# A change to a kernel

A Trainium2 kernel in raw Bass. Each change is traced through the code before it is run; then its result is given, and at the end why.

## The inputs

The reference program's inputs, by name, type and shape:

~~~text
L0_attn_a_x: float32 [16, 256, 128]
L0_attn_a_Wq: float32 [128, 128]
L0_attn_a_bq: float32 [128]
L0_attn_a_Wk: float32 [128, 128]
L0_attn_a_bk: float32 [128]
L0_attn_a_Wv: float32 [128, 128]
L0_attn_a_bv: float32 [128]
L0_attn_b_w_tor: float32 [128, 128]
L0_attn_b_b_tor: float32 [128]
L0_attn_b_in_proj_w: float32 [384, 128]
L0_attn_b_in_proj_b: float32 [384]
L0_attn_b_out_w: float32 [128, 128]
L0_attn_b_out_b: float32 [128]
L0_ffn_Wr: float32 [128, 8]
L0_ffn_Wg: float32 [8, 128, 512]
L0_ffn_Wu: float32 [8, 128, 512]
L0_ffn_Wd: float32 [8, 512, 128]
~~~

## The kernel

This version passes the check below. Parts that the changes do not touch are left out, as marked.

~~~python
from contextlib import ExitStack
import numpy as np
import concourse.bass as bass
from concourse import mybir
F32 = mybir.dt.float32
F32R = mybir.dt.float32r
BF16 = mybir.dt.bfloat16
I32 = mybir.dt.int32
U32 = mybir.dt.uint32
ALU = mybir.AluOpType
ACT = mybir.ActivationFunctionType
X = mybir.AxisListType.X
P = 128
ROWS, POSITIONS, D = 16, 256, 128
TOKENS = ROWS * POSITIONS
TILES = TOKENS // P
HEADS, HD = 16, 8
SCALE = 1.0 / float(np.sqrt(np.float32(HD)))
EPS = 1e-5
BATCH = 4
TB = BATCH * P
BATCHES = TILES // BATCH
SLOTS = 6
STACK = SLOTS * HD
EXPERTS, HIDDEN, TOPK = 8, 512, 2
CHUNKS = HIDDEN // P
DEPTH_SCALE = float(1.0 / np.sqrt(12))
REGION = TOKENS + P
# ... lines 29 to 35 stand in the diff
    c = np.zeros((P, C_END), np.float32)
    p = np.arange(P)
# ... lines 38 to 53 left out
    def __init__(self, sem, per=1):
        self.sem, self.per = sem, per
    def start(self, eng):
        eng.sem_inc(self.sem, 2 * self.per)
    def wait(self, eng, n, part=None):
        eng.wait_ge(self.sem, n * self.per + (2 * self.per + (self.per if part is None else part)))
    def before(self, eng, n, back):
        eng.wait_ge(self.sem, n * self.per + (3 - back) * self.per)
class Chain:
    def __init__(self, sem, eng, per):
        self.sem, self.eng, self.per = sem, eng, per
        self.count = 0
    def item(self, n):
        self.n, self.count = n, 0
# ... lines 68 to 71 left out
    def close(self):
        assert self.count == self.per, (self.count, self.per)
def settle(k, eng):
    eng.sem_inc(k.idle, 1)
def emptied(eng, sem, n, s, per):
    if s >= 2:
        eng.wait_ge(sem, (n - s % 2) * (per // 2))
def loop(eng, step, first, unroll, passes, end):
    for t in range(first):
        step(t, t)
    if passes:
        with eng.Fori(0, passes) as i:
            for v in range(unroll):
                step(i * unroll + (first + v), first + v)
    for t in range(first + unroll * passes, end):
        step(t, t)
class Kernel:
    pass
def allocate(nc, ctx):
    k = Kernel()
    k.nc = nc
    def sb(name, shape, dt=F32):
        return ctx.enter_context(nc.sbuf_tensor(name, shape, dt))
    k.idle = ctx.enter_context(nc.semaphore("idle"))
    k.used = []
    def sem(name):
        k.used.append(nc.alloc_semaphore(name))
        return k.used[-1]
    k.sem = sem
    k.bank = [ctx.enter_context(nc.psum_tensor(f"bank{i}", [P, 512], F32)) for i in range(8)]
    k.stream = sb("stream", [P, TILES, D])
    k.const = sb("const", [P, C_END])
    k.ident = k.const[:, C_IDENT:C_UPPER]
    k.upper = sb("upper", [P, P], BF16)
# ... lines 106 to 116 stand in the diff
    k.norm_x = [sb(f"norm_x{u}", [P, BATCH, D]) for u in range(2)]
    k.stats = [sb(f"stats{u}", [P, BATCH, 6]) for u in range(2)]
    k.moments = [sb(f"moments{u}", [P, BATCH, 2]) for u in range(2)]
    k.rstd = [sb(f"rstd{u}", [P, BATCH]) for u in range(2)]
    k.xT = [sb(f"xT{u}", [P, TB]) for u in range(2)]
# ... lines 122 to 173 stand in the diff
    chain.link(last)
    settle(k, chain.eng)
# ... lines 176 to 182 stand in the diff
        last = nc.vector.tensor_scalar(
            k.norm_x[u][:, t, :], src[:, bass.ds(n * BATCH + t, 1), :].rearrange("p a c -> p (a c)"),
            k.moments[u][:, t, 0:1], k.rstd[u][:, t:t + 1], ALU.subtract, ALU.mult)
    last.then_inc(ready.sem, 1)
def root_of_variance(k, pool, n, u, moments, rooted):
    moments.wait(pool, n)
    settle(k, pool)
    k.nc.gpsimd.tensor_scalar(k.rstd[u][:, :], k.moments[u][:, :, 1], EPS, None, ALU.add).then_inc(rooted.sem, 1)
    rooted.wait(pool, n, 1)
    k.nc.gpsimd.tensor_tensor(k.rstd[u][:, :], k.rstd[u][:, :], k.const[:, C_ROOT:C_END].to_broadcast([P, BATCH]), ALU.pow).then_inc(rooted.sem, 1)
# ... lines 193 to 345 stand in the diff
    second = half == 1
    blk = 32 if second else 64
    nb = P // blk
    group = P // blk
    rounds = HEADS // 2
    turns = HEADS // group
    width = HEADS * blk
    sem = lambda name, per=1: Signal(k.sem(f"att_{tag}_{name}"), per)
    scored, shifted, risen = sem("scored"), sem("shifted"), sem("risen")
    turned, turned_copied = sem("turned"), sem("turned_copied", 2)
    values, mixed, even, summed, based = sem("values"), sem("mixed"), sem("even"), sem("summed"), sem("based")
    back, back_copied, mapped, mapped_added = sem("back"), sem("back_copied"), sem("mapped"), sem("mapped_added")
# ... lines 358 to 373 stand in the diff
        most = [sb(f"most{u}", [P, HEADS]) for u in range(2)]
        inv = [sb(f"inv{u}", [P, HEADS]) for u in range(2)]
# ... lines 376 to 378 left out
        block = ctx.enter_context(nc.Block())
        def scores(u, a):
            return psS[u][a][:, 0:rounds * blk].rearrange("p (h c) -> p h c", c=blk)
        @block.sync
# ... lines 383 to 404 stand in the diff
                x.start(pool)
            for u in range(2):
                for a in range(2):
                    for b in range(nb):
                        nc.gpsimd.tensor_copy(vx[u][:, b, a, :, HD],
                                              mask.rearrange("p (h e) -> p h e", e=HD)[:, :, 0])
# ... lines 411 to 421 stand in the diff
                if s >= 2 and s - 2 < TILES:
# ... lines 423 to 425 left out
                    if second:
                        back.before(pool, m, 2)
                        nc.gpsimd.tensor_tensor(mix[u][:, :], mix[u][:, :], k.rows[:, 1, :], ALU.add).then_inc(summed.sem, 1)
                        mapped_added.before(pool, m, 2)
                        settle(k, pool)
                        nc.gpsimd.tensor_tensor(base[u][:, :], tile, k.rows[:, 2, :], ALU.add).then_inc(based.sem, 1)
                    else:
                        chain.item(m)
                        settle(k, pool)
# ... lines 435 to 454 stand in the diff
                                                    tile_position=(64 * a, b * blk))
                last.then_inc(scored.sem, 1)
            def mixing(n, s):
                u = s % 2
                turned_copied.wait(pe, n)
                values.wait(pe, n)
# ... lines 461 to 477 left out
            def turn_back(n, s):
# ... lines 479 to 481 left out
                nc.tensor.transpose(psE[:, 0:P], mix[s % 2][:, :], k.ident).then_inc(back.sem, 1)
            def map_out(n, s):
                back_copied.wait(pe, n)
                nc.tensor.matmul(psE[:, P:2 * P], mixT[s % 2][:, :], k.wout[:, :], start=True, stop=True).then_inc(mapped.sem, 1)
            def step(n, s):
# ... lines 487 to 492 left out
                if 1 <= s < TILES + 1:
# ... lines 494 to 500 stand in the diff
                x.start(dve)
            chain = Chain(chain_sem, dve, 3 if second else 2)
            bias = k.const[:, C_BIAS:C_MASK_A].unsqueeze(1).to_broadcast([P, rounds, blk]) if second else None
            def soften(n, s):
                u = s % 2
                chain.item(n)
                scored.wait(dve, n)
# ... lines 508 to 540 left out
            def add_map(n, s):
                mapped.wait(dve, n)
                based.wait(dve, n)
                nc.vector.tensor_tensor(k.stream[:, bass.ds(n, 1), :].rearrange("p a c -> p (a c)"), psE[:, P:2 * P],
                                        base[s % 2][:, :], ALU.add).then_inc(mapped_added.sem, 1)
            def step(n, s):
# ... lines 547 to 552 left out
                for _ in range(chain.per - chain.count):
# ... lines 554 to 560 stand in the diff
                x.start(act)
            def step(n, s):
# ... lines 563 to 565 left out
                if second and 3 <= s < TILES + 3:
                    m, u = n - 3, (s - 3) % 2
                    back.wait(act, m)
                    nc.scalar.activation(mixT[u][:, :], psE[:, 0:P], ACT.Copy).then_inc(back_copied.sem, 1)
                if 1 <= s < TILES + 1:
                    m, u = n - 1, (s - 1) % 2
                    turned.wait(act, m)
                    mixed.before(act, m, 2)
                    half_turns = turns // 2
                    for j in range(2):
# ... lines 576 to 582 stand in the diff
    sem = lambda name, per=1: Signal(k.sem(f"route_{tag}_{name}"), per)
    normed, turned, copied, moments, rooted = sem("normed"), sem("turned"), sem("copied"), sem("moments"), sem("rooted", 2)
# ... lines 585 to 587 left out
    chain_sem, table_sem, totals, tails, settled = (
        k.sem(f"route_{tag}_{x}") for x in ("chain", "table", "totals", "tails", "settled"))
    per_batch = TOPK * BATCH
    psT = [k.bank[0], k.bank[1]]
    psL, psR, psC = k.bank[2], k.bank[3], k.bank[4]
    with ExitStack() as ctx:
        sb = lambda name, shape, dt=F32: ctx.enter_context(nc.sbuf_tensor(f"route_{tag}_{name}", shape, dt))
# ... lines 595 to 621 left out
        block = ctx.enter_context(nc.Block())
# ... lines 623 to 691 left out
        def _(act):
            for x in (copied, risen):
                x.start(act)
            def step(n, s):
                u = s % 2
                turned.wait(act, n)
                logits.before(act, n, 2)
                nc.scalar.activation(k.xT[u][:, :], psT[u][:, :], ACT.Copy).then_inc(copied.sem, 1)
                gap.wait(act, n)
                placed.before(act, n, 2)
                nc.scalar.activation(rise[u][:, :], less[u][:, :], ACT.Exp).then_inc(risen.sem, 1)
            loop(act, step, 0, 2, BATCHES // 2, BATCHES)
        @block.vector
        def _(dve):
            for x in (moments, normed, gap, read, picked, placed):
                x.start(dve)
            chain = Chain(chain_sem, dve, 12)
            nc.vector.memset(seen[0][:, :], 0.0)
            base = k.const[:, C_BASE:C_STEP]
            number = k.const[:, C_EXPERT:C_BASE]
# ... lines 712 to 718 stand in the diff
                ins.then_inc(read.sem, 1)
# ... lines 720 to 729 left out
                nc.vector.tensor_tensor(less[u][:, :], top[u][:, :, 1], top[u][:, :, 0], ALU.subtract).then_inc(gap.sem, 1)
# ... lines 731 to 796 left out
    sem = lambda name, per=1: Signal(k.sem(f"moe_{tag}_{name}"), per)
    turned, high, low, gated, upped, glowing, hidden = (sem(x) for x in ("turned", "high", "low", "gated", "upped", "glowing", "hidden"))
    crossed, crossed_copied, downed, out_ready = sem("crossed"), sem("crossed_copied"), sem("downed"), sem("out_ready")
    loaded = [k.sem(f"moe_{tag}_loaded{u}") for u in range(2)]
    stored = [k.sem(f"moe_{tag}_stored{u}") for u in range(2)]
    psG, psU = k.bank[0:2], k.bank[2:4]
    psH, psX, psY = k.bank[4], k.bank[5], k.bank[6]
    FIRST, PASSES = 3, (STEPS - 4) // 2
    with ExitStack() as ctx:
        sb = lambda name, shape, dt=F32: ctx.enter_context(nc.sbuf_tensor(f"moe_{tag}_{name}", shape, dt))
        rows = [sb(f"rows{u}", [P, D]) for u in range(2)]
        hi = [sb(f"hi{u}", [P, P], F32R) for u in range(2)]
        lo = [sb(f"lo{u}", [P, P], F32R) for u in range(2)]
# ... lines 810 to 813 left out
        block = ctx.enter_context(nc.Block())
        @block.sync
        def _(sp):
            def step(n, s):
                u = s % 2
                row = sp.value_load(k.table[0:1, bass.ds(n, 1), 0:1].rearrange("p a c -> p (a c)"), min_val=0, max_val=REGION_ROWS - P)
                if s >= 2:
                    turned.before(sp, n, 2)
                sp.dma_start(rows[u][:, :], d.routed[bass.ds(row, P), :]).then_inc(loaded[u], 16)
            loop(sp, step, FIRST, 2, PASSES, STEPS)
        @block.gpsimd
        def _(pool):
            def step(n, s):
                u = s % 2
                out_ready.wait(pool, n)
                settle(k, pool)
                pool.dma_start(d.expert[bass.ds(n * P, P), :], out[u][:, :]).then_inc(stored[u], 16)
            loop(pool, step, FIRST, 2, PASSES, STEPS)
            for u in range(2):
                pool.wait_ge(stored[u], 16 * STEPS // 2)
# ... lines 834 to 929 left out
def combine(k, d, layer):
# ... lines 931 to 933 left out
    sem = lambda name, per=1: Signal(k.sem(f"join_{tag}_{name}"), per)
    placed, first, joined = sem("placed"), sem("first"), sem("joined")
    loaded = [k.sem(f"join_{tag}_loaded{u}") for u in range(4)]
    fetched = [k.sem(f"join_{tag}_fetched{u}") for u in range(4)]
    stored = [k.sem(f"join_{tag}_stored{u}") for u in range(4)]
    by_position = lambda ap, n: ap.rearrange("(s b) c -> b s c", s=ROWS)[bass.ds(n * (P // ROWS), P // ROWS), :, :]
    with ExitStack() as ctx:
        sb = lambda name, shape, dt=F32: ctx.enter_context(nc.sbuf_tensor(f"join_{tag}_{name}", shape, dt))
# ... lines 942 to 945 left out
        block = ctx.enter_context(nc.Block())
# ... lines 947 to 964 left out
            def _(act):
                def step(n, s):
                    u = s % 4
                    joined.wait(act, n)
                    act.dma_start(by_position(d.out, n), kept[u][:, :]).then_inc(stored[u], 16)
                loop(act, step, 0, 4, TILES // 4, TILES)
                for u in range(4):
                    act.wait_ge(stored[u], 16 * TILES // 4)
        @block.gpsimd
        def _(pool):
            def step(n, s):
                u = s % 4
                placed.wait(pool, n)
                if s >= 4:
                    pool.wait_ge(joined.sem, n - 1)
                settle(k, pool)
                for j in range(TOPK):
                    pool.indirect_dma_start(got[u][:, j, :], None, d.expert[:, :],
                                            bass.IndirectOffsetOnAxis(ap=place[u][:, j:j + 1], axis=0)).then_inc(fetched[u], 16)
            loop(pool, step, 4, 4, (TILES - 4) // 4, TILES)
        @block.vector
        def _(dve):
# ... lines 987 to 992 left out
            def join(n, s):
# ... lines 994 to 998 left out
                to = kept[u][:, :] if last_layer else k.stream[:, bass.ds(n, 1), :].rearrange("p a c -> p (a c)")
# ... lines 1000 to 1022 left out
def kernel(**inputs):
# ... lines 1024 to 1026 left out
    from concourse.bass_utils import run_bass_kernel_spmd as _run
    a, b, f = ({n[len(p):]: _np.asarray(v) for n, v in inputs.items() if n.startswith(p)} for p in _P)
# ... lines 1029 to 1039 stand in the diff
    }
    nc = _bacc.Bacc("TRN2", target_bir_lowering=False, num_devices=1)
    d, arrays = Arrays(), {}
    ap = {}
    for name, v in given.items():
        v = _np.ascontiguousarray(v)
# ... lines 1046 to 1054 stand in the diff
    d.kept = scratch("kept", (TOKENS, D), F32)
    d.route = scratch("route", (TOKENS, 4), F32)
# ... lines 1057 to 1060 left out
~~~

## The check

Each version is built for the chip and then run in the instruction-level simulator with its race detector on. The run must end, and the outputs must be finite and agree with the reference within bounds. A version can fail by a data race, a semaphore race, a deadlock, NaN or inf, wrong values, a read of memory that it has not written, or a refusal by the build. The simulator fills memory that was never written with NaN and refuses most reads of bytes that still belong to an earlier tile.

## Change 1, to the kernel above

~~~diff
--- before.py
+++ after.py
@@ -29,7 +29,6 @@
 STEPS = 72
 SPARE = STEPS - TOPK * TOKENS // P
 REGION_ROWS = EXPERTS * REGION + SPARE * P
-PAIR = 2 * P
 C_IDENT, C_UPPER, C_BIAS, C_MASK_A, C_MASK_B, C_EXPERT, C_BASE, C_STEP, C_ROOT, C_END = (int(x) for x in np.cumsum(
     [0, P, P, 32, 64, 64, EXPERTS, EXPERTS, STEPS, 1]))
 def constants():
@@ -106,11 +105,11 @@
     k.ones = sb("ones", [P, P], BF16)
     k.zeros = sb("zeros", [P, D])
     k.table = sb("table", [1, STEPS, 2], I32)
-    k.split = sb("split", [P, 5, 2, D], F32R)
+    k.split = sb("split", [P, 4, 2, D], F32R)
     k.wv = [sb("wv_a", [P, D]), sb("wv_b", [P, D])]
     k.wout = sb("wout", [P, D])
     k.wr = sb("wr", [P, EXPERTS])
-    k.cols = sb("cols", [P, 5])
+    k.cols = sb("cols", [P, 4])
     k.rows = sb("rows", [P, 3, D])
     k.wgu = sb("wgu", [P, EXPERTS, 2, 2, HIDDEN], F32R)
     k.wd = sb("wd", [P, EXPERTS, CHUNKS, D])
@@ -122,52 +121,63 @@
     return k
 def setup(k, d):
     nc = k.nc
-    loaded, staged, split_hi, split_lo = (k.sem(f"setup_{x}") for x in ("loaded", "staged", "hi", "lo"))
-    stage_sem = [k.sem(f"setup_stage{u}") for u in range(2)]
+    loaded, staged, folded, whole_ready, cleared = (
+        k.sem(f"setup_{x}") for x in ("loaded", "staged", "folded", "whole", "cleared"))
+    TORUS, Q, K, V = 2, 3, 4, 5
     with ExitStack() as ctx:
-        stage = ctx.enter_context(nc.sbuf_tensor("stage", [P, 2, 2, HIDDEN], F32))
-        raw = ctx.enter_context(nc.sbuf_tensor("raw", [P, 5, D], F32))
+        sb = lambda name, shape: ctx.enter_context(nc.sbuf_tensor(f"setup_{name}", shape, F32))
+        raw = sb("raw", [P, 6, D])
+        whole = sb("whole", [P, 4, D])
+        cols = sb("cols", [P, 5])
+        spread = sb("spread", [P, P])
         block = ctx.enter_context(nc.Block())
-        fixed = [(k.const[:, :], d.const[:, :]), (raw[:, :, :], d.w_split.rearrange("w c f -> c w f")),
-                 (k.wv[0][:, :], d.wv[0]), (k.wv[1][:, :], d.wv[1]), (k.wout[:, :], d.wout),
-                 (k.wr[:, :], d.wr), (k.cols[:, :], d.cols),
+        fixed = [(raw[:, :, :], d.w_split.rearrange("w c f -> c w f")), (cols[:, :], d.cols),
+                 (k.const[:, :], d.const[:, :]),
                  (k.stream[:, :, :], d.x.rearrange("(t p) c -> p t c", p=P)),
-                 (k.wd[:, :, :, :], d.wd.rearrange("e (j p) c -> p e j c", p=P))]
+                 (k.wv[0][:, :], d.wv), (k.wout[:, :], d.wout), (k.wr[:, :], d.wr)]
+        psF, psB = k.bank[0], k.bank[1]
         @block.sync
         def _(sp):
+            for r in range(3):
+                sp.dma_start(k.rows[:, r, :], d.rows[r:r + 1, :].to_broadcast([P, D])).then_inc(loaded, 16)
             for dst, src in fixed:
                 sp.dma_start(dst, src).then_inc(loaded, 16)
-            for r in range(3):
-                sp.dma_start(k.rows[:, r, :], d.rows[r:r + 1, :].to_broadcast([P, D])).then_inc(loaded, 16)
-            for e in range(EXPERTS):
-                if e >= 2:
-                    sp.wait_ge(split_lo, e - 1)
-                for j, w in enumerate((d.wg, d.wu)):
-                    sp.dma_start(stage[:, e % 2, j, :], w[e, :, :]).then_inc(stage_sem[e % 2], 16)
             sp.wait_ge(staged, 1)
             for j in range(SPARE):
                 sp.dma_start(d.routed[EXPERTS * REGION + j * P:EXPERTS * REGION + (j + 1) * P, :],
-                             k.zeros[:, :]).then_inc(loaded, 16)
-            sp.wait_ge(loaded, 16 * (len(fixed) + 3 + SPARE))
+                             k.zeros[:, :]).then_inc(cleared, 16)
+            sp.wait_ge(loaded, 16 * (len(fixed) + 3))
+            sp.wait_ge(cleared, 16 * SPARE)
+        @block.tensor
+        def _(pe):
+            pe.wait_ge(staged, 2)
+            nc.tensor.matmul(psF[:, 0:3 * D], raw[:, TORUS, :], raw[:, Q:V + 1, :], start=True, stop=True)
+            for j, w in enumerate((Q, K)):
+                nc.tensor.matmul(psB[:, j:j + 1], raw[:, w, :], cols[:, TORUS:TORUS + 1], start=True, stop=True)
+            nc.tensor.matmul(psB[:, P:2 * P], spread[:, :], raw[:, V, :], start=True, stop=True).then_inc(folded, 1)
         @block.vector
         def _(dve):
             nc.vector.memset(k.ones[:, :], 1.0)
             nc.vector.memset(k.zeros[:, :], 0.0).then_inc(staged, 1)
             dve.wait_ge(loaded, 16 * (len(fixed) + 3))
+            nc.vector.tensor_copy(spread[:, :], cols[:, TORUS:TORUS + 1].to_broadcast([P, P])).then_inc(staged, 1)
             nc.vector.tensor_copy(k.upper[:, :], k.const[:, C_UPPER:C_BIAS])
-            nc.vector.tensor_copy(k.split[:, :, 0, :], raw[:, :, :]).then_inc(staged, 1)
-            dve.wait_ge(staged, 2)
-            nc.vector.tensor_tensor(k.split[:, :, 1, :], raw[:, :, :], k.split[:, :, 0, :].bitcast(F32), ALU.subtract)
-            for e in range(EXPERTS):
-                dve.wait_ge(split_hi, e + 1)
-                nc.vector.tensor_tensor(k.wgu[:, e, :, 1, :], stage[:, e % 2, :, :],
-                                        k.wgu[:, e, :, 0, :].bitcast(F32), ALU.subtract).then_inc(split_lo, 1)
-        @block.scalar
-        def _(act):
-            for e in range(EXPERTS):
-                act.wait_ge(stage_sem[e % 2], 32 * (e // 2 + 1))
-                nc.scalar.activation(k.wgu[:, e, :, 0, :], stage[:, e % 2, :, :], ACT.Copy).then_inc(split_hi, 1)
-def normalise(k, chain, n, u, src, moments, rooted, ready, free=None):
+            nc.vector.tensor_scalar(whole[:, 0, :], raw[:, 0, :], SCALE, None, ALU.mult)
+            nc.vector.tensor_copy(whole[:, 1, :], raw[:, 1, :])
+            nc.vector.tensor_scalar(k.cols[:, 0:1], cols[:, 0:1], SCALE, None, ALU.mult)
+            nc.vector.tensor_copy(k.cols[:, 1:2], cols[:, 1:2])
+            dve.wait_ge(folded, 1)
+            nc.vector.tensor_scalar(whole[:, 2, :], psF[:, 0:D], SCALE, None, ALU.mult)
+            nc.vector.tensor_copy(whole[:, 3, :], psF[:, D:2 * D]).then_inc(whole_ready, 1)
+            nc.vector.tensor_copy(k.wv[1][:, :], psF[:, 2 * D:3 * D])
+            nc.vector.tensor_tensor(k.rows[:, 1, :], k.rows[:, 1, :], psB[:, P:2 * P], ALU.add)
+            nc.vector.tensor_scalar(k.cols[:, 2:3], psB[:, 0:1], cols[:, Q:Q + 1], SCALE, ALU.add, ALU.mult)
+            nc.vector.tensor_tensor(k.cols[:, 3:4], psB[:, 1:2], cols[:, K:K + 1], ALU.add)
+            dve.wait_ge(whole_ready, 1)
+            nc.vector.tensor_copy(k.split[:, :, 0, :], whole[:, :, :]).then_inc(whole_ready, 1)
+            dve.wait_ge(whole_ready, 2)
+            nc.vector.tensor_tensor(k.split[:, :, 1, :], whole[:, :, :], k.split[:, :, 0, :].bitcast(F32), ALU.subtract)
+def measure(k, chain, n, u, src, moments):
     nc = k.nc
     for t in range(BATCH):
         last = nc.vector.bn_stats(k.stats[u][:, t, :], src[:, bass.ds(n * BATCH + t, 1), :].rearrange("p a c -> p (a c)"))
@@ -176,7 +186,10 @@
     for t in range(BATCH):
         last = nc.vector.bn_aggr(k.moments[u][:, t, :], k.stats[u][:, t, :])
     last.then_inc(moments.sem, 1)
-    rooted.wait(chain.eng, n)
+def normalise(k, dve, n, u, src, moments, rooted, ready, free=None):
+    nc = k.nc
+    moments.wait(dve, n)
+    rooted.wait(dve, n)
     if free:
         free()
     for t in range(BATCH):
@@ -193,153 +206,173 @@
 def project(k, d, half):
     nc = k.nc
     tag = "ab"[half]
-    second = half == 1
-    W = [2, 3, 4] if second else [None, 0, 1]
+    prepare = half == 0
     sem = lambda name, per=1: Signal(k.sem(f"proj_{tag}_{name}"), per)
     normed, turned, copied, high, low = (sem(x) for x in ("normed", "turned", "copied", "high", "low"))
-    torus, torus_copied, torus_high, torus_low = (sem(x) for x in ("torus", "torus_copied", "torus_high", "torus_low"))
     moments, rooted = sem("moments"), sem("rooted", 2)
-    q_ready, k_ready, v_ready = sem("q"), sem("k"), sem("v")
-    q_out, k_out, v_out = sem("q_out"), sem("k_out"), sem("v_out")
-    part0, rest1, part1, part2 = sem("part0"), sem("rest1"), sem("part1"), sem("part2")
+    q_ready, k_ready, v_ready, v_out = sem("q"), sem("k"), sem("v"), sem("v_out")
+    part0, rest1, part1, part2 = sem("part0", 2), sem("rest1", 2), sem("part1"), sem("part2")
     stored = [k.sem(f"proj_{tag}_stored{u}") for u in range(2)]
+    staged = [k.sem(f"proj_{tag}_staged{u}") for u in range(2)] if prepare else None
+    wd_loaded = k.sem(f"proj_{tag}_wd")
+    weights_high, weights_low = sem("weights_high"), sem("weights_low")
     chain_sem = k.sem(f"proj_{tag}_chain")
-    stores = 7
-    psT = [k.bank[0], k.bank[1]]
-    psq, psk, psv, pst = k.bank[2], k.bank[3], k.bank[4], k.bank[5]
+    stores = 5
+    psT, psq, psk, psv = (k.bank[2 * j:2 * j + 2] for j in range(4))
+    FIRST, END = 4, BATCHES + 3
+    PASSES = (BATCHES - FIRST) // 2
+    assert EXPERTS == BATCHES
     with ExitStack() as ctx:
         sb = lambda name, shape, dt=F32: ctx.enter_context(nc.sbuf_tensor(f"proj_{tag}_{name}", shape, dt))
         hi = [sb(f"hi{u}", [P, TB], F32R) for u in range(2)]
         lo = [sb(f"lo{u}", [P, TB], F32R) for u in range(2)]
-        xt = [sb(f"xt{u}", [P, TB]) for u in range(2)] if second else k.xT
-        qk = [sb(f"qk{u}", [P, 2, TB]) for u in range(2)]
+        rest = [sb(f"rest{u}", [P, 2, TB]) for u in range(2)]
         parts = [sb(f"parts{u}", [P, 3, 2, TB], BF16) for u in range(2)]
         v = [sb(f"v{u}", [P, BATCH, D]) for u in range(2)]
+        stage = [sb(f"stage{u}", [P, 2, HIDDEN]) for u in range(2)] if prepare else None
         block = ctx.enter_context(nc.Block())
-        final_copied, final_high, final_low = (torus_copied, torus_high, torus_low) if second else (copied, high, low)
-        def three(out, w, u, first=True):
-            for j, (a, b) in enumerate(((0, hi), (1, hi), (0, lo))):
-                last = nc.tensor.matmul(out[:, :], k.split[:, w, a, :], b[u][:, :], start=j == 0, stop=j == 2)
-            return last
+        bias = lambda side: k.cols[:, 2 * half + side:2 * half + side + 1]
         @block.sync
         def _(sp):
             def step(n, s):
-                u = s % 2
-                part2.wait(sp, n)
-                at = bass.ds(n * TB, TB)
-                for j, (slot, many) in enumerate(((0, 3), (3, 2), (5, 1))):
-                    sp.dma_start(d.stack[0, :, slot:slot + many, at],
-                                 parts[u][:, j:j + 1, 0, :].to_broadcast([P, many, TB])).then_inc(stored[u], 16)
-                    sp.dma_start(d.stack[1, :, slot:slot + many, at], parts[u][:, 0:many, 1, :]).then_inc(stored[u], 16)
-                v_out.wait(sp, n)
-                sp.dma_start(d.v[at, :].rearrange("(t p) c -> p t c", p=P), v[u][:, :, :]).then_inc(stored[u], 16)
-            loop(sp, step, 0, 2, BATCHES // 2, BATCHES)
+                if prepare and s < EXPERTS:
+                    if s >= 2:
+                        weights_low.before(sp, n, 2)
+                        settle(k, sp)
+                    for j, w in enumerate((d.wg, d.wu)):
+                        sp.dma_start(stage[s % 2][:, j, :], w[bass.ds(n, 1), :, :].rearrange("a c h -> (a c) h"))\
+                            .then_inc(staged[s % 2], 16)
+                if 2 <= s < BATCHES + 2:
+                    m, u = n - 2, s % 2
+                    v_out.wait(sp, m)
+                    sp.dma_start(d.v[bass.ds(m * TB, TB), :].rearrange("(t p) c -> p t c", p=P), v[u][:, :, :]).then_inc(stored[u], 16)
+                if s >= 3:
+                    m, u = n - 3, (s - 3) % 2
+                    part2.wait(sp, m)
+                    part1.wait(sp, m)
+                    for side in range(2):
+                        for a in range(2):
+                            sp.dma_start(d.parts[side, bass.ds(m, 1), a].rearrange("m j e h t -> (m e h) j t"),
+                                         parts[u][64 * a:64 * (a + 1), :, side, :]).then_inc(stored[u], 16)
+            loop(sp, step, FIRST, 2, PASSES, END)
+            if prepare:
+                sp.dma_start(k.wd[:, :, :, :], d.wd.rearrange("e (j p) c -> p e j c", p=P)).then_inc(wd_loaded, 16)
+                sp.wait_ge(wd_loaded, 16)
             for u in range(2):
                 sp.wait_ge(stored[u], 16 * stores * BATCHES // 2)
         @block.vector
         def _(dve):
             chain = Chain(chain_sem, dve, 1)
-            for x in (moments, normed, high, torus_high, q_out, part0):
+            for x in (moments, normed, high, rest1, weights_low):
                 x.start(dve)
             def step(n, s):
-                u = s % 2
-                chain.item(n)
-                normalise(k, chain, n, u, k.stream, moments, rooted, normed, lambda: turned.before(dve, n, 2))
-                chain.close()
-                copied.wait(dve, n)
-                q_ready.before(dve, n, 2)
-                k_ready.before(dve, n, 2)
-                nc.vector.tensor_copy(hi[u][:, :], k.xT[u][:, :]).then_inc(high.sem, 1)
-                if second:
-                    torus.wait(dve, n)
-                    torus_copied.wait(dve, n)
-                    low.wait(dve, n)
-                    nc.vector.tensor_copy(hi[u][:, :], xt[u][:, :]).then_inc(torus_high.sem, 1)
-                q_ready.wait(dve, n)
-                rest1.before(dve, n, 2)
-                part0.before(dve, n, 1)
-                nc.vector.tensor_scalar(qk[u][:, 0, :], psq[:, :], k.cols[:, W[1]:W[1] + 1], SCALE,
-                                        ALU.add, ALU.mult).then_inc(q_out.sem, 1)
-                k_out.wait(dve, n)
-                q_out.wait(dve, n)
-                emptied(dve, stored[u], n, s, 16 * stores)
-                nc.vector.tensor_copy(parts[u][:, 0, :, :], qk[u][:, :, :]).then_inc(part0.sem, 1)
-            loop(dve, step, 2, 2, BATCHES // 2 - 1, BATCHES)
+                if 1 <= s < BATCHES + 1:
+                    normalise(k, dve, n - 1, (s - 1) % 2, k.stream, moments, rooted, normed,
+                              lambda: turned.before(dve, n - 1, 2))
+                if s < BATCHES:
+                    chain.item(n)
+                    measure(k, chain, n, s % 2, k.stream, moments)
+                    chain.close()
+                if 2 <= s < BATCHES + 2:
+                    m, u = n - 2, s % 2
+                    part2.before(dve, m, 2)
+                    part1.before(dve, m, 2)
+                    for side, ps in enumerate((psq, psk)):
+                        part0.wait(dve, m, side + 1)
+                        nc.vector.scalar_tensor_tensor(rest[u][:, side, :], ps[u][:, :], bias(side), parts[u][:, 0, side, :],
+                                                       ALU.add, ALU.subtract).then_inc(rest1.sem, 1)
+                if 1 <= s < BATCHES + 1:
+                    m, u = n - 1, (s - 1) % 2
+                    copied.wait(dve, m)
+                    q_ready.before(dve, m, 2)
+                    k_ready.before(dve, m, 2)
+                    nc.vector.tensor_copy(hi[u][:, :], k.xT[u][:, :]).then_inc(high.sem, 1)
+                if prepare and s < EXPERTS:
+                    weights_high.wait(dve, n)
+                    nc.vector.tensor_tensor(k.wgu[:, bass.ds(n, 1), :, 1, :].rearrange("p a j h -> p (a j) h"), stage[s % 2][:, :, :],
+                                            k.wgu[:, bass.ds(n, 1), :, 0, :].rearrange("p a j h -> p (a j) h").bitcast(F32),
+                                            ALU.subtract).then_inc(weights_low.sem, 1)
+            loop(dve, step, FIRST, 2, PASSES, END)
         @block.scalar
         def _(act):
-            for x in (copied, torus_copied, k_out, v_out, part1):
+            for x in (copied, part0, v_out, part1, weights_high):
                 x.start(act)
             def step(n, s):
-                u = s % 2
-                turned.wait(act, n)
-                low.before(act, n, 2)
-                v_ready.before(act, n, 2)
-                nc.scalar.activation(k.xT[u][:, :], psT[u][:, :], ACT.Copy).then_inc(copied.sem, 1)
-                if second:
-                    torus.wait(act, n)
-                    torus_low.before(act, n, 2)
-                    nc.scalar.activation(xt[u][:, :], pst[:, :], ACT.Identity, bias=k.cols[:, W[0]:W[0] + 1])\
-                        .then_inc(torus_copied.sem, 1)
-                k_ready.wait(act, n)
-                part0.before(act, n, 2)
-                rest1.before(act, n, 2)
-                nc.scalar.activation(qk[u][:, 1, :], psk[:, :], ACT.Identity, bias=k.cols[:, W[2]:W[2] + 1])\
-                    .then_inc(k_out.sem, 1)
-                v_ready.wait(act, n)
-                emptied(act, stored[u], n, s, 16 * stores)
-                nc.scalar.activation(v[u][:, :, :].rearrange("p t c -> p (t c)"), psv[:, :], ACT.Copy).then_inc(v_out.sem, 1)
-                rest1.wait(act, n)
-                nc.scalar.activation(parts[u][:, 1, :, :], qk[u][:, :, :], ACT.Copy).then_inc(part1.sem, 1)
-            loop(act, step, 2, 2, BATCHES // 2 - 1, BATCHES)
+                if s >= 3:
+                    m, u = n - 3, (s - 3) % 2
+                    rest1.wait(act, m)
+                    nc.scalar.activation(parts[u][:, 1, :, :], rest[u][:, :, :], ACT.Copy).then_inc(part1.sem, 1)
+                project_side = lambda side, ps, ready: (
+                    ready.wait(act, n - 2),
+                    emptied(act, stored[s % 2], n - 2, s - 2, 16 * stores),
+                    nc.scalar.activation(parts[s % 2][:, 0, side, :], ps[s % 2][:, :], ACT.Identity, bias=bias(side))
+                    .then_inc(part0.sem, 1))
+                if 2 <= s < BATCHES + 2:
+                    project_side(0, psq, q_ready)
+                if 1 <= s < BATCHES + 1:
+                    m, u = n - 1, (s - 1) % 2
+                    turned.wait(act, m)
+                    low.before(act, m, 2)
+                    v_ready.before(act, m, 2)
+                    nc.scalar.activation(k.xT[u][:, :], psT[u][:, :], ACT.Copy).then_inc(copied.sem, 1)
+                if 2 <= s < BATCHES + 2:
+                    project_side(1, psk, k_ready)
+                    v_ready.wait(act, n - 2)
+                    nc.scalar.activation(v[s % 2][:, :, :].rearrange("p t c -> p (t c)"), psv[s % 2][:, :], ACT.Copy).then_inc(v_out.sem, 1)
+                if prepare and s < EXPERTS:
+                    act.wait_ge(staged[s % 2], (n - s % 2) * 16 + 32)
+                    nc.scalar.activation(k.wgu[:, bass.ds(n, 1), :, 0, :].rearrange("p a j h -> p (a j) h"), stage[s % 2][:, :, :],
+                                         ACT.Copy).then_inc(weights_high.sem, 1)
+            loop(act, step, FIRST, 2, PASSES, END)
         @block.gpsimd
         def _(pool):
-            for x in (rooted, low, torus_low, rest1, part2):
+            for x in (rooted, low, part2):
                 x.start(pool)
             def step(n, s):
-                u = s % 2
-                root_of_variance(k, pool, n, u, moments, rooted)
-                high.wait(pool, n)
-                q_ready.before(pool, n, 2)
-                k_ready.before(pool, n, 2)
-                nc.gpsimd.tensor_tensor(lo[u][:, :], k.xT[u][:, :], hi[u][:, :].bitcast(F32), ALU.subtract).then_inc(low.sem, 1)
-                if second:
-                    torus_high.wait(pool, n)
-                    nc.gpsimd.tensor_tensor(lo[u][:, :], xt[u][:, :], hi[u][:, :].bitcast(F32), ALU.subtract)\
-                        .then_inc(torus_low.sem, 1)
-                part0.wait(pool, n)
-                nc.gpsimd.tensor_tensor(qk[u][:, :, :], qk[u][:, :, :], parts[u][:, 0, :, :], ALU.subtract).then_inc(rest1.sem, 1)
-                part1.wait(pool, n)
-                nc.gpsimd.tensor_tensor(parts[u][:, 2, :, :], qk[u][:, :, :], parts[u][:, 1, :, :], ALU.subtract).then_inc(part2.sem, 1)
-            loop(pool, step, 0, 2, BATCHES // 2, BATCHES)
+                if s < BATCHES:
+                    root_of_variance(k, pool, n, s % 2, moments, rooted)
+                if s >= 3:
+                    m, u = n - 3, (s - 3) % 2
+                    part1.wait(pool, m)
+                    nc.gpsimd.tensor_tensor(parts[u][:, 2, :, :], rest[u][:, :, :], parts[u][:, 1, :, :], ALU.subtract).then_inc(part2.sem, 1)
+                if 1 <= s < BATCHES + 1:
+                    m, u = n - 1, (s - 1) % 2
+                    high.wait(pool, m)
+                    q_ready.before(pool, m, 2)
+                    k_ready.before(pool, m, 2)
+                    nc.gpsimd.tensor_tensor(lo[u][:, :], k.xT[u][:, :], hi[u][:, :].bitcast(F32), ALU.subtract).then_inc(low.sem, 1)
+            loop(pool, step, FIRST, 2, PASSES, END)
         @block.tensor
         def _(pe):
-            for x in (turned, torus, q_ready, k_ready, v_ready):
+            for x in (turned, q_ready, k_ready, v_ready):
                 x.start(pe)
             def step(n, s):
-                u = s % 2
-                normed.wait(pe, n)
-                copied.before(pe, n, 2)
-                for t in range(BATCH):
-                    last = nc.tensor.transpose(psT[u][:, t * P:(t + 1) * P], k.norm_x[u][:, t, :], k.ident)
-                last.then_inc(turned.sem, 1)
-                low.wait(pe, n)
-                high.wait(pe, n)
-                if second:
-                    torus_copied.before(pe, n, 1)
-                    three(pst, W[0], u).then_inc(torus.sem, 1)
-                    torus_high.wait(pe, n)
-                    torus_low.wait(pe, n)
-                q_out.before(pe, n, 1)
-                three(psq, W[1], u).then_inc(q_ready.sem, 1)
-                k_out.before(pe, n, 1)
-                three(psk, W[2], u).then_inc(k_ready.sem, 1)
-                final_copied.wait(pe, n)
-                v_out.before(pe, n, 1)
-                for t in range(BATCH):
-                    last = nc.tensor.matmul(psv[:, t * D:(t + 1) * D], xt[u][:, t * P:(t + 1) * P],
-                                            k.wv[half][:, :], start=True, stop=True)
-                last.then_inc(v_ready.sem, 1)
-            loop(pe, step, 0, 2, BATCHES // 2, BATCHES)
+                if 2 <= s < BATCHES + 2:
+                    m, u = n - 2, s % 2
+                    high.wait(pe, m)
+                    low.wait(pe, m)
+                    part0.before(pe, m, 2)
+                    rest1.before(pe, m, 2)
+                    for w, (ps, ready) in enumerate(((psq, q_ready), (psk, k_ready))):
+                        for j, (a, b) in enumerate(((0, hi), (1, hi), (0, lo))):
+                            last = nc.tensor.matmul(ps[u][:, :], k.split[:, 2 * half + w, a, :], b[u][:, :], start=j == 0, stop=j == 2)
+                        last.then_inc(ready.sem, 1)
+                if 1 <= s < BATCHES + 1:
+                    m, u = n - 1, (s - 1) % 2
+                    normed.wait(pe, m)
+                    copied.before(pe, m, 2)
+                    for t in range(BATCH):
+                        last = nc.tensor.transpose(psT[u][:, t * P:(t + 1) * P], k.norm_x[u][:, t, :], k.ident)
+                    last.then_inc(turned.sem, 1)
+                if 2 <= s < BATCHES + 2:
+                    m, u = n - 2, s % 2
+                    copied.wait(pe, m)
+                    v_out.before(pe, m, 2)
+                    for t in range(BATCH):
+                        last = nc.tensor.matmul(psv[u][:, t * D:(t + 1) * D], k.xT[u][:, t * P:(t + 1) * P],
+                                                k.wv[half][:, :], start=True, stop=True)
+                    last.then_inc(v_ready.sem, 1)
+            loop(pe, step, FIRST, 2, PASSES, END)
 def attend(k, d, half):
     nc = k.nc
     tag = "ab"[half]
@@ -358,16 +391,16 @@
     loaded = [k.sem(f"att_{tag}_loaded{u}") for u in range(2)]
     chain_sem = k.sem(f"att_{tag}_chain")
     pool_sem = k.sem(f"att_{tag}_pool")
-    loads = 4 + group
+    loads = 12 + group
     psS = [k.bank[2 * u:2 * u + 2] for u in range(2)]
     psP = k.bank[4:6]
     psO, psE = k.bank[6], k.bank[7]
     mask = k.const[:, C_MASK_B:C_EXPERT] if second else k.const[:, C_MASK_A:C_MASK_B]
     with ExitStack() as ctx:
         sb = lambda name, shape, dt=F32: ctx.enter_context(nc.sbuf_tensor(f"att_{tag}_{name}", shape, dt))
-        qs = [sb(f"q{m}", [P, rounds, PAIR], BF16) for m in range(2)]
-        ks = [sb(f"k{m}", [P, rounds, PAIR], BF16) for m in range(2)]
-        vd = [sb(f"v{m}", [P, 2 * nb, D]) for m in range(2)]
+        qs = [sb(f"q{m}", [P, rounds, TB], BF16) for m in range(2)]
+        ks = [sb(f"k{m}", [P, rounds, TB], BF16) for m in range(2)]
+        vd = [sb(f"v{m}", [P, BATCH * nb, D]) for m in range(2)]
         vx = [sb(f"vx{u}", [P, nb, 2, rounds, HD + 1]) for u in range(2)]
         prob = [sb(f"prob{u}", [P, HEADS, blk]) for u in range(2)]
         probT = [sb(f"probT{u}", [P, turns, P]) for u in range(2)]
@@ -383,22 +416,22 @@
         def _(sp):
             def step(m, s):
                 v = s % 2
-                if isinstance(m, int) and m < 2:
-                    pass
-                else:
-                    sp.wait_ge(scored.sem, m * 2 + (2 * 1 - 2))
-                    sp.wait_ge(values.sem, m * 2 + (2 * 1 - 2))
-                at = bass.ds(m * PAIR, PAIR)
-                for side, to in ((0, qs), (1, ks)):
-                    for a in range(2):
-                        src = d.stack[side, :, :, at].rearrange("(h a e) s t -> a (e s) h t", a=2, e=HD)
-                        sp.dma_start(to[v][64 * a:64 * a + STACK, :, :], src[a]).then_inc(loaded[v], 16)
+                if s >= 2:
+                    sp.wait_ge(scored.sem, m * BATCH + (2 - BATCH))
+                    sp.wait_ge(values.sem, m * BATCH + (2 - BATCH))
+                at = bass.ds(m * TB, TB)
+                for a in range(2):
+                    q_part, k_part = (d.parts[side, bass.ds(m, 1), a].rearrange("m j e h t -> (m j) e (h t)") for side in range(2))
+                    for j, (slot, many) in enumerate(((0, 3), (3, 2), (5, 1))):
+                        to = slice(64 * a + slot * HD, 64 * a + (slot + many) * HD)
+                        sp.dma_start(qs[v][to, :, :], q_part[j:j + 1].to_broadcast([many, HD, rounds * TB])).then_inc(loaded[v], 16)
+                        sp.dma_start(ks[v][to, :, :], k_part[0:many]).then_inc(loaded[v], 16)
                 for g in range(group):
                     src = d.v[at, :].rearrange("(b q) c -> q b c", q=blk)
                     sp.dma_start(vd[v][blk * g:blk * (g + 1), :, :], src).then_inc(loaded[v], 16)
-            loop(sp, step, 2, 2, (TILES // 2 - 2) // 2, TILES // 2)
-        def pair_loaded(eng, n, s):
-            eng.wait_ge(loaded[s // 2 % 2], (n - s % 4) * (4 * loads) + 16 * loads)
+            loop(sp, step, 2, 2, BATCHES // 2 - 1, BATCHES)
+        def batch_loaded(eng, n, s):
+            eng.wait_ge(loaded[s // BATCH % 2], (n - s % 8) * (2 * loads) + 16 * loads)
         @block.gpsimd
         def _(pool):
             for x in (values, summed, based):
@@ -411,11 +444,11 @@
             chain = Chain(pool_sem, pool, 1)
             def step(n, s):
                 if s < TILES:
-                    pair_loaded(pool, n, s)
+                    batch_loaded(pool, n, s)
                     mixed.before(pool, n, 2)
                     for a in range(2):
                         for b in range(nb):
-                            vb = vd[s // 2 % 2][:, (s % 2) * nb + b, :].rearrange("p (h a e) -> p a h e", a=2, e=HD)
+                            vb = vd[s // BATCH % 2][:, (s % BATCH) * nb + b, :].rearrange("p (h a e) -> p a h e", a=2, e=HD)
                             last = nc.gpsimd.tensor_tensor(vx[s % 2][:, b, a, :, 0:HD], vb[:, a],
                                                            mask.rearrange("p (h e) -> p h e", e=HD), ALU.mult)
                     last.then_inc(values.sem, 1)
@@ -435,20 +468,20 @@
                         chain.link(nc.gpsimd.tensor_tensor(base[u][:, :], tile, k.rows[:, 0, :], ALU.add))
                         settle(k, pool)
                         nc.gpsimd.tensor_tensor(tile, mix[u][:, :], base[u][:, :], ALU.add).then_inc(summed.sem, 1)
-            loop(pool, step, 4, 4, (TILES - 4) // 4, TILES + 2)
+            loop(pool, step, 8, 8, TILES // 8 - 1, TILES + 2)
         @block.tensor
         def _(pe):
             for x in (scored, turned, mixed, back, mapped):
                 x.start(pe)
             def score(n, s):
-                pair_loaded(pe, n, s)
+                batch_loaded(pe, n, s)
                 shifted.before(pe, n, 2)
                 settle(k, pe)
-                u, v = s % 2, s // 2 % 2
+                u, v = s % 2, s // BATCH % 2
                 for h in range(rounds):
                     for a in range(2):
                         for b in range(nb):
-                            at = slice((s % 2) * P + b * blk, (s % 2) * P + (b + 1) * blk)
+                            at = slice((s % BATCH) * P + b * blk, (s % BATCH) * P + (b + 1) * blk)
                             rows = slice(64 * a, 64 * a + STACK)
                             last = nc.tensor.matmul(psS[u][a][b * blk:(b + 1) * blk, h * blk:(h + 1) * blk],
                                                     qs[v][rows, h, at], ks[v][rows, h, at], start=True, stop=True,
@@ -494,7 +527,7 @@
                     turn(n - 1, s - 1)
                 if second and 3 <= s < TILES + 3:
                     map_out(n - 3, s - 3)
-            loop(pe, step, 4, 4, (TILES - 4) // 4, TILES + 3)
+            loop(pe, step, 8, 8, TILES // 8 - 1, TILES + 3)
         @block.vector
         def _(dve):
             for x in (shifted, even, mapped_added):
@@ -554,7 +587,7 @@
                     dve.sem_inc(chain_sem, 1)
                 if second and 3 <= s < TILES + 3:
                     add_map(n - 3, s - 3)
-            loop(dve, step, 4, 4, (TILES - 4) // 4, TILES + 3)
+            loop(dve, step, 8, 8, TILES // 8 - 1, TILES + 3)
         @block.scalar
         def _(act):
             for x in (risen, turned_copied, back_copied):
@@ -576,7 +609,7 @@
                         b, c = (j, 0) if turns == 8 else (0, j * half_turns * P)
                         nc.scalar.activation(probT[u][:, j * half_turns:(j + 1) * half_turns, :].rearrange("p i t -> p (i t)"),
                                              psP[b][:, c:c + half_turns * P], ACT.Copy).then_inc(turned_copied.sem, 1)
-            loop(act, step, 4, 4, (TILES - 4) // 4, TILES + 3)
+            loop(act, step, 8, 8, TILES // 8 - 1, TILES + 3)
 def route(k, d, layer):
     nc = k.nc
     tag = "ab"[layer]
@@ -712,7 +745,8 @@
             def step(n, s):
                 u = s % 2
                 chain.item(n)
-                normalise(k, chain, n, u, k.stream, moments, rooted, normed,
+                measure(k, chain, n, u, k.stream, moments)
+                normalise(k, dve, n, u, k.stream, moments, rooted, normed,
                           lambda: emptied(dve, sent[u], n, s, 16 * per_batch))
                 logits.wait(dve, n)
                 ins = nc.vector.tensor_copy(logit[u][:, :, :], psL[:, 0:BATCH * EXPERTS].rearrange("p (t e) -> p t e", e=EXPERTS))
@@ -1029,11 +1063,12 @@
     E_ = D
     wq, wk, wv = (b["in_proj_w"][j * E_:(j + 1) * E_].T for j in range(3))
     bq, bk, bv = (b["in_proj_b"][j * E_:(j + 1) * E_] for j in range(3))
+    order = lambda w: w.reshape(*w.shape[:-1], HEADS // 2, 2, HD).swapaxes(-3, -1).swapaxes(-3, -2).reshape(w.shape)
     given = {
         "x": a["x"].reshape(TOKENS, D),
-        "w_split": _np.stack([a["Wq"], a["Wk"], b["w_tor"].T, wq, wk]),
-        "wv_a": a["Wv"], "wv_b": wv, "wout": b["out_w"].T, "wr": f["Wr"],
-        "cols": _np.stack([a["bq"], a["bk"], b["b_tor"], bq, bk], axis=1),
+        "w_split": _np.stack([order(a["Wq"]), order(a["Wk"]), b["w_tor"], order(wq), order(wk), wv]),
+        "wv": a["Wv"], "wout": b["out_w"].T, "wr": f["Wr"],
+        "cols": _np.stack([order(a["bq"]), order(a["bk"]), b["b_tor"], order(bq), order(bk)], axis=1),
         "rows": _np.stack([a["bv"], bv, b["out_b"]]),
         "wg": f["Wg"], "wu": f["Wu"], "wd": f["Wd"],
         "const": constants(),
@@ -1046,9 +1081,9 @@
         arrays[f"in_{name}"] = v
         ap[name] = nc.dram_tensor(f"in_{name}", v.shape, _mybir.dt.from_np(v.dtype), kind="ExternalInput").ap()
     d.x, d.w_split, d.wout, d.wr, d.cols, d.rows = (ap[n] for n in ("x", "w_split", "wout", "wr", "cols", "rows"))
-    d.wv, d.wg, d.wu, d.wd, d.const = [ap["wv_a"], ap["wv_b"]], ap["wg"], ap["wu"], ap["wd"], ap["const"]
+    d.wv, d.wg, d.wu, d.wd, d.const = ap["wv"], ap["wg"], ap["wu"], ap["wd"], ap["const"]
     scratch = lambda name, shape, dt: nc.dram_tensor(name, shape, dt).ap()
-    d.stack = scratch("stack", (2, D, SLOTS, TOKENS), BF16)
+    d.parts = scratch("parts", (2, BATCHES, 2, 3, HD, HEADS // 2, TB), BF16)
     d.v = scratch("v_rows", (TOKENS, D), F32)
     d.routed = scratch("routed", (REGION_ROWS, D), F32)
     d.expert = scratch("expert_out", (STEPS * P, D), F32)
~~~

### Trace

1. The diff, hunk by hunk.
   - `PAIR` is removed.
   - `k.split` shrinks to 4 weights and `k.cols` to 4 columns.
   - `setup` is rewritten: `raw` has 6 matrices; `whole`, `cols`, `spread`, PSUM `psF`/`psB` (banks 0, 1) and semaphores `folded`, `whole_ready`, `cleared` are new.
   - `normalise` is divided into `measure` and `normalise`.
   - `project` becomes a pipeline over 11 steps with two banks each for `psT, psq, psk, psv`; the expert weight staging and the `wd` load move into half 0.
   - `attend` loads 512-token batches from `d.parts`, with `loads = 12 + group` and unroll 8.
   - `route` calls both new helpers.
   - On the host, `order` permutes channels, `w_tor` is untransposed, and `wv` joins `w_split`.

2. Setup counts. `fixed` has 7 entries and there are 3 row loads, so `loaded` ends at 160. DVE waits for 160. The spare stores now count on `cleared`, so no other increment can meet the `loaded` wait. `staged` reaches 1 at the memset and 2 at the `spread` copy, which follows the `loaded` wait. PE's `wait_ge(staged, 2)` therefore covers `raw`, `cols` and `spread`.

3. Is the fold algebraically right? Formerly torus = (w_tor.T).T @ x, then q = wq.T @ torus. The new stationary must be w_tor.T @ wq. `matmul(psF[:, 0:3 * D], raw[:, TORUS, :], raw[:, Q:V + 1, :])` computes lhsT.T @ rhs with lhsT = w_tor, which is that product. The q bias is wq.T @ b_tor plus bq, from `psB[:, 0:1]` and `cols[:, Q:Q+1]` (index 3 = bq). The v bias is b_tor.T @ wv on every row through `spread`, added to `k.rows[:, 1, :]`, which the second half adds to `mix`. `SCALE` multiplies weights and bias of q alone. The values agree.

4. PSUM in setup: 384 fp32 columns fit a bank. The three `psB` groups each start and stop alone at disjoint columns; `start` clears bits, not data, as the Trainium skill's PSUM page states. `folded` sits on the last matmul, and matmuls complete in order, so DVE reads neither bank while PE writes. Each DVE instruction has one PSUM input. The rhs is [P,3,128] against an output [P,384]: the element counts agree; a stricter shape check in the builder cannot be seen here.

5. The same-engine read of `whole`: `whole_ready` reaches 1 at the last of four writes, and DVE waits for 1 before splitting and for 2 before reading `split[..., 0, :]`. The fence is complete.

6. Project loops: `FIRST=4`, `PASSES=2`, `END=11`. Steps 0..3 are static, 4..7 are in the loop with s = 4, 5, and 8, 9, 10 are static. In the loop all guards hold for both s. At s=8 items 7 (m=n-1), 6 and 5 are handled; at s=9 `2 <= s < 10` takes item 7; at s=10 only m=7 through n-3. Every stage covers 0..7.

7. Do stage waits form a cycle? At step s, DVE `normalise(n-1)` needs `rooted(n-1)`, from Pool step s-1, which needs `moments(n-1)` from DVE step s-1. PE q and k of n-2 need `high`, `low` from step s-1. ACT begins with part1(n-3), needing DVE's `rest1` of step s-1; then q of n-2; then waits for `turned(n-1)`, which needs only DVE's first action and PE. DVE waits for both `part0` values and then `copied(n-1)`, both already reachable. Pool's part2 needs part1 from ACT's first action; its `high(n-1)` follows. SP issues weight loads before its `v_out` and `part2` waits. Each edge points to earlier work.

8. `emptied` with five stores: item 2 is handled by ACT at s=4, with `stored[0] >= (2-0)*40 = 80`, all five DMAs of item 0. Those parts stores are issued by SP at step 3 after `part2(0)`. v(2) cannot be counted early, since it is issued only after ACT writes it. Item 3: `(3-1)*40 = 80` on slot 1. At item 7: `6*40 = 240`, three items. The final wait is 16*5*4 = 320 per slot, exactly the issued total.

9. Slot reuse. `rest[u]` is rewritten after `part1.before` and `part2.before` of m-2. With per=2, `part0.before(pe, m, 2)` waits 2m+2, which is start 4 plus m-1 complete items; `rest1` is the same, so `psq[u]`, `psk[u]` are free of both readers. DVE reads `psq[u]` only after `part0.wait(dve, m, 1)` = 2m+5, when ACT's read is finished, so no two engines share a bank. `xT[u]` waits for `low` (behind `high`) and `v_ready`. `hi[u]` waits for q and k, which PE issued after `low`, covering Pool's read. `rstd[u]` for n is written after `moments(n)`, later in DVE order than `normalise(n-2)`.

10. Weight staging: `staged[s%2]` waits 32 for n=0, 64 for n=2, and (7-1)*16+32 = 128 for n=7; two DMAs give 32 per item. Loads of n+2 need `weights_low(n)`, which follows ACT's wait and both reads. The regrouping of `wgu[:, ds(n,1), :, a, :]` is uniform: j step 1024, expert step 2048. `wd` is waited for before half 0 ends.

11. Operands: `scalar_tensor_tensor` has PSUM fp32 and SBUF bf16 inputs and a [P,1] scalar, starting in one quadrant. It gives (ps+bias)-part0, matching the old remainder. GpSimd gets SBUF only.

12. Layout of `d.parts`. `order` maps (h,a,e) to (a,e,h), so partition 64a+8e+h. The store writes `(m e h) j t`: steps e = 4096, h = 512 merge; m has size 1. Attention reads [j, e, (h t)] into partitions 64a + 8*slot + e. q slots get parts 0,0,0,1,1,2 and k slots 0,1,2,0,1,0, as before; both use one contraction order. Is the shape [24,8,512] against [3,8,4096] refused? The kernel's `by_position(d.out, n)` is [8,16,128] against [128,128], so DMA shapes may differ where the flat order agrees.

   The merge `(m j)` has m step 196608 against 3*32768 = 98304, which is no uniform run, but m has size 1. The table load merges `(a c)` with steps 2 and 1 at sizes 1, which indicates such dims are dropped; this narrows the risk without proving the whole case.

13. Attention counts: 2*3*2 = 12 plus `group`. `batch_loaded` waits 16*loads for n=0..3 on slot 0 and n=4..7 on slot 1; for n=8, 8*2*loads + 16*loads = 32*loads, the second batch on slot 0; n=31 gives 24*2*loads + 16*loads = 64*loads, four batches. SP at m=2 waits `scored >= 6`: start 2 plus tiles 0..3; m=7 waits 26, tiles through 23, batch 5. Loops: 8+3*8 = 32, then the tail. `vd` has 4*nb blocks, read at `(s % 4) * nb + b`, at most 4*nb-1.

14. Space: attention adds 16 KiB for q/k and up to 8 KiB for `vd`. Persistent tensors are near 115 KiB and this block near 65 KiB, under about 208 KiB by a wide margin. The left-out chain lines cannot be judged; printed `Chain` use gives `measure` one link against per=1, and `route` keeps its link total.

15. Weighing: no race, cycle or wrong index was found. The riskiest new access is ACT overwriting `parts[u]` and `v[u]` two items later, closed by `emptied(act, stored[s % 2], n - 2, s - 2, 16 * stores)`. What remains is a builder refusal over the size-1 merge or the 3-D matmul operand. The forecast is that the version passes.

Verdict before the run: it passes the check (chance of passing: 80 in 100).

### Result

The version passed the check.

## Why change 1 passed

A near version failed with a semaphore race:

~~~text
SemaphoreRace: DVE (I-84) waits for semaphore $101 setup_loaded >= 160, which can be met by SP (I-52) (incremented it to 16), SP (I-53) (incremented it to 32), SP (I-54) (incremented it to 48), SP (I-55) (incremented it to 64), SP (I-56) (incremented it to 80), SP (I-57) (incremented it to 96), SP (I-58) (incremented it to 112), SP (I-59) (incremented it to 128), SP (I-60) (incremented it to 144), SP (I-61) (incremented it to 160) and also by SP (I-60) (incremented it to 144), SP (I-61) (incremented it to 160), SP (I-63) (incremented it to 176), SP (I-64) (incremented it to 192), SP (I-65) (incremented it to 208), SP (I-66) (incremented it to 224), SP (I-67) (incremented it to 240), SP (I-68 [cut]
~~~

From that version to this one (the hunks that bear on the fault; 15 others are left out):

~~~diff
--- before.py
+++ after.py
@@ -123,5 +122,6 @@
 def setup(k, d):
     nc = k.nc
-    loaded, staged, folded, whole_ready = (k.sem(f"setup_{x}") for x in ("loaded", "staged", "folded", "whole"))
+    loaded, staged, folded, whole_ready, cleared = (
+        k.sem(f"setup_{x}") for x in ("loaded", "staged", "folded", "whole", "cleared"))
     TORUS, Q, K, V = 2, 3, 4, 5
     with ExitStack() as ctx:
@@ -146,6 +146,7 @@
             for j in range(SPARE):
                 sp.dma_start(d.routed[EXPERTS * REGION + j * P:EXPERTS * REGION + (j + 1) * P, :],
-                             k.zeros[:, :]).then_inc(loaded, 16)
-            sp.wait_ge(loaded, 16 * (len(fixed) + 3 + SPARE))
+                             k.zeros[:, :]).then_inc(cleared, 16)
+            sp.wait_ge(loaded, 16 * (len(fixed) + 3))
+            sp.wait_ge(cleared, 16 * SPARE)
         @block.tensor
         def _(pe):
~~~

It could most easily have broken in `setup`. DVE waits once for `loaded` at `16 * (len(fixed) + 3)`, which is 16 × 10 = 160, before it reads `raw`, `cols` and the rest. SP issues the ten loads and then waits only for `staged` at 1, the memset of `k.zeros`, so the eight spare stores can be in flight beside the loads.

In the near version those stores also ended in `.then_inc(loaded, 16)`. The message says that the wait for 160 can be met by the ten increments from I-52 to I-61, and also by a set that goes on with I-63 to 176, I-64 to 192 and further. Those later ones are the spare stores.

In this version they increment `cleared`, so 160 is the highest value `loaded` can reach and only all ten loads give it. SP waits for `cleared` separately at `16 * SPARE`, which is 128.

The rule comes from the message: increments of another set must not be able to meet a wait. The Trainium skill's DMA page agrees: DMAs in flight on one semaphore can fill each other's count before the data has landed. The simulator accepted the version. It was not run on a chip.

The trace in hindsight. Step 2 decided it: ten loads give 160, and the stores on `cleared` cannot meet that wait. Recounted and right: 80, 240 and 320 for `stored`, 128 for `staged` at item 7, 32 and 64 times `loads`, and 6 and 26 for `scored`. The pass settles for this build the doubts of steps 4 and 12: the 3-D moving operand `raw[:, Q:V + 1, :]`, the merge `(m j)` with a size-1 `m`, and the DMA shapes [24, 8, 512] against [3, 8, 4096] were accepted. Step 14's claim about `measure` and its one link rested partly on left-out `Chain` lines, as that step says itself. The last step named `emptied` as the riskiest place, while the near version broke at the wait step 2 had closed.

To carry over. When a change puts further DMAs behind loads that another engine awaits on a semaphore, check that every later increment on that same semaphore is ordered after the wait or after the loads' increments; the awaited total should need every load.
